# A change to a kernel

A Trainium2 kernel in raw Bass. Each change is traced through the code before it is run; then its result is given, and at the end why.

## The inputs

The reference program's inputs, by name, type and shape:

~~~text
x: float32 [3125, 128]
src: int32 [50000]
dst: int32 [50000]
edge_attr_32: float32 [50000, 32]
L0_gnn_W1: float32 [512, 128]
L0_gnn_b1: float32 [512]
L0_gnn_W2: float32 [128, 512]
L0_gnn_b2: float32 [128]
L1_gnn_epsilon: float32 [1]
L1_gnn_We: float32 [32, 128]
L1_gnn_be: float32 [128]
L1_gnn_W1: float32 [128, 128]
L1_gnn_b1: float32 [128]
L1_gnn_g1: float32 [128]
L1_gnn_beta1: float32 [128]
L1_gnn_W2: float32 [128, 128]
L1_gnn_b2: float32 [128]
L1_gnn_g2: float32 [128]
L1_gnn_beta2: float32 [128]
L2_gnn_W1: float32 [128, 128]
L2_gnn_b1: float32 [128]
L2_gnn_W2: float32 [128, 128]
L2_gnn_b2: float32 [128]
L3_gnn_Mw: float32 [3, 128, 256]
L3_gnn_Mb: float32 [3, 128]
L3_gnn_Uw: float32 [3, 128, 1664]
L3_gnn_Ub: float32 [3, 128]
L3_gnn_bn_g: float32 [3, 128]
L3_gnn_bn_b: float32 [3, 128]
L3_gnn_mix_w: float32 [3, 128, 128]
L3_gnn_mix_b: float32 [3, 128]
L3_gnn_ln_g: float32 [3, 128]
L3_gnn_ln_b: float32 [3, 128]
~~~

## The kernel

This version passes the check below. Parts that the changes do not touch are left out, as marked.

~~~python
from contextlib import ExitStack
import numpy as np
import concourse.bass as bass
from concourse import mybir
F32 = mybir.dt.float32
BF16 = mybir.dt.bfloat16
F16 = mybir.dt.float16
I32 = mybir.dt.int32
ALU = mybir.AluOpType
ACT = mybir.ActivationFunctionType
AX = mybir.AxisListType
RMAX = bass.bass_isa.ReduceOp.max
ds = bass.ds
P = 128
N = 3125
E = 50000
D = 128
NB = -(-N // P)
NP = NB * P
HID = 512
HC = HID // P
AE = 33
WD = 64
NW = NP // WD
# ... lines 25 to 30 stand in the diff
ROUND = 12582912.0
BN_EPS = 1e-5
CB = 512
NCB = -(-NP // CB)
LT = 768
LC = 512
TW = 3
TC = 4
EC = 9
ET = 3
EG = -(-(-(-E // P)) // EC)
NT = -(-(-(-E // P)) // ET)
EL = -(-E // P) - EC * (EG - 1)
ETURNS = [NB // 3, (EG - 2 - 3 * (NB // 3)) // 3]
assert EG - 2 == 3 * sum(ETURNS) and -(-E // P) <= TC * P
EP0 = 3 * EC
V_X3, V_LAYER = 18, 5
S_X3, S_LAYER = 6, 2
MM3 = 5 * NB + 7
# ... lines 50 to 81 left out
def gnn_kernel(nc, ins, out):
# ... lines 83 to 88 left out
    with ExitStack() as ctx:
        def sb(name, shape, dt):
            return ctx.enter_context(nc.sbuf_tensor(name, shape, dt))
        def sem(name):
            return ctx.enter_context(nc.semaphore(name))
# ... lines 94 to 103 left out
        deg = sb("deg", [P, NB], F32)
# ... lines 105 to 108 left out
        d_self = sb("d_self", [P, NB], F32)
        root = sb("root", [P, NB], F32)
        dinv = sb("dinv", [P, NB], F32)
        rdeg = sb("rdeg", [P, NB], F32)
        log4 = sb("log4", [P, NB], F32)
        inv4 = sb("inv4", [P, NB], F32)
        ones = sb("ones", [P, P], F32)
        end_idx = sb("end_idx", [P, NB], I32)
        end_f = sb("end_f", [P, NB], F32)
        some = sb("some", [P, NB], F32)
# ... lines 119 to 176 left out
        sums = sbb("sums", [P, NW], F32)
        most = sbb("most", [P, 2], F32)
# ... lines 179 to 192 left out
        cum = sbb("cum", [P, NB + 1], F32)
        bctx.close()
        hs = sb("hs", [P, NB, 6, D], BF16)
        slab = [sb(f"slab{i}", [P, NB * P], BF16) for i in range(3)]
        slab_rest = sb("slab_rest", [P, NB * P], BF16)
        agg = sb("agg", [P, NB, D], F32)
# ... lines 199 to 211 left out
        ends = hs[:].rearrange("p b s f -> p (b s f)").bitcast(F32)[:, 0:NB * 2 * D].rearrange(
            "p (b s f) -> p b s f", b=NB, s=2)
        own_max = hs[:].rearrange("p b s f -> p (b s f)").bitcast(F32)[:, NB * 2 * D:NB * 3 * D].rearrange(
# ... lines 215 to 253 left out
        s_part0 = sem("s_part0")
# ... lines 255 to 259 left out
        s_before = sem("s_before")
        s_most = sem("s_most")
# ... lines 262 to 290 left out
        s_mid = sem("s_mid")
        s_hs = sem("s_hs")
# ... lines 293 to 298 left out
        s_trc = sem("s_trc")
        s_mm = sem("s_mm")
        s_res = sem("s_res")
        s_xt = sem("s_xt")
        s_xc = sem("s_xc")
        s_gm = sem("s_gm")
        s_g = sem("s_g")
        s_mix_now = sem("s_mix_now")
        s_shifted = sem("s_shifted")
        s_mix_row = sem("s_mix_row")
        s_ones16 = sem("s_ones16")
        s_mixed = sem("s_mixed")
        s_leak = sem("s_leak")
        s_rstd = sem("s_rstd")
        s_leaked = sem("s_leaked")
        s_added = sem("s_added")
        s_norm = sem("s_norm")
        s_hid = sem("s_hid")
        s_hidr = sem("s_hidr")
# ... lines 318 to 323 stand in the diff
        s_merged = sem("s_merged")
        s_y = sem("s_y")
        s_e = sem("s_e")
        s_grp = sem("s_grp")
        s_bu = sem("s_bu")
        s_ab = sem("s_ab")
        s_a_out = sem("s_a_out")
        s_gat = [sem(f"s_gat{i}") for i in range(RING)]
        s_run = sem("s_run")
        s_idx = sem("s_idx")
        s_last_turned = sem("s_last_turned")
        s_carry_t = sem("s_carry_t")
        s_carry_back = sem("s_carry_back")
        s_carry = sem("s_carry")
        s_carry_mm = sem("s_carry_mm")
        s_own = sem("s_own")
        s_sel = sem("s_sel")
        s_sel_turned = sem("s_sel_turned")
        s_sel_copy = sem("s_sel_copy")
# ... lines 343 to 365 left out
        def bank(i):
            return psum[:, i * 512:(i + 1) * 512]
# ... lines 368 to 379 left out
        def beside_edges(eng, c, body, group, normal=None, unroll=False, opening=None):
            first, before = (3 * sum(ETURNS[0:c]), sum(ETURNS[0:c]))
            def turn(i, edges, past):
                for s in range(3):
# ... lines 384 to 387 left out
                    elif body is not None:
                        body(3 * i + s, s, i)
                    if edges:
                        group(3 * i + (first + s), s, i + before, EC)
# ... lines 392 to 401 left out
            if c == 1:
                group(EG - 2, 0, sum(ETURNS), EC)
                group(EG - 1, 1, sum(ETURNS), EL)
# ... lines 405 to 407 left out
                elif body is not None or normal is not None:
# ... lines 409 to 416 left out
        def _(sp):
# ... lines 418 to 433 left out
            def counts(c, n):
                sp.wait_ge(s_spmm, NB * c + 3)
                sp.sem_inc(s_past, 1)
# ... lines 437 to 465 left out
            sp.wait_ge(s_rows, V_X3)
            sp.dma_start(x3_dram, x[:]).then_inc(s_x3, 16)
            for l in range(LAYERS):
                for i in range(NG):
                    sp.wait_ge(s_g, NG * l + i + 1)
                    sp.dma_start(a_dram[GB * i * P:(GB * i + GB) * P, :].rearrange("(b p) f -> p b f", p=P),
                                 g[:, GB * i:GB * i + GB, :]).then_inc(s_a_out, 16)
# ... lines 473 to 481 left out
                sp.wait_ge(s_hs, 10 * l + 30)
                sp.dma_start(agg[:].rearrange("p b f -> p (b f)"), sel_dram).then_inc(s_sel_in, 16)
# ... lines 484 to 505 left out
            sp.wait_ge(s_rows, V_X3 + V_LAYER * LAYERS + 2)
# ... lines 507 to 513 left out
        def _(pool):
            pool.sem_inc(s_tile, TW)
            pool.sem_inc(s_count, 1)
            pool.sem_inc(s_part1, 2)
            pool.sem_inc(s_store0, 16)
            pool.sem_inc(s_store1, 16)
            pool.sem_inc(s_ef_mm, 3 * ET)
            pool.sem_inc(s_ef, ET)
            pool.sem_inc(s_erun, EP0)
            for slot in range(3):
                pool.sem_inc(s_eout[slot], 16)
            pool.sem_inc(s_rest_used, 1)
            pool.sem_inc(s_spmm, 3)
            pool.sem_inc(s_agg, 3)
            pool.sem_inc(s_ut, 2)
            pool.sem_inc(s_vtr, 1)
            pool.sem_inc(s_var, 4)
            pool.sem_inc(s_vturned, 1)
            pool.sem_inc(s_vmm, 1)
            pool.sem_inc(s_take, 3)
            pool.sem_inc(s_vu, 1)
            pool.sem_inc(s_grp, NG)
            for slot in range(RING):
                pool.sem_inc(s_st[slot], 16)
            pool.sem_inc(s_prime, 1)
            nc.gpsimd.memset(ones[:], 1.0).then_inc(s_node, 1)
# ... lines 540 to 552 left out
                                    base=1, pattern=[[-1, P]], channel_multiplier=1).then_inc(s_const, 1)
            nc.gpsimd.affine_select(out=corner[:], in_=identity[:], compare_op=ALU.not_equal, fill=1.0,
                                    base=1 - P, pattern=[[-P, P]], channel_multiplier=1).then_inc(s_const, 1)
            pool.wait_ge(s_const, 9)
            nc.gpsimd.affine_select(out=identity[:], in_=identity[:], compare_op=ALU.not_equal, fill=1.0,
                                    base=0, pattern=[[-1, P]], channel_multiplier=1).then_inc(s_const, 1)
            nc.gpsimd.memset(far_row[:, 0:D], FAR)
            nc.gpsimd.memset(far_row[:, D:2 * D], -FAR)
            nc.gpsimd.memset(eps[:, 0:1], BN_EPS)
            nc.gpsimd.memset(eps[:, 1:2], 1e-30)
            nc.gpsimd.iota(iota_p[:], [[1, P]], base=0, channel_multiplier=0,
                           allow_small_or_imprecise_dtypes=True)
            nc.gpsimd.memset(carry_t[:, 0, 0:1], -MARK)
            nc.gpsimd.memset(carry_t[:, 1, 0:1], MARK).then_inc(s_const, 1)
            pool.wait_ge(s_row_idx, 1)
            for b in range(NB):
                nc.gpsimd.indirect_dma_start(
                    row_dst[:, b, :], None, ins["in_dst_pt"],
                    bass.IndirectOffsetOnAxis(ap=row_idx[:, b:b + 1], axis=0)).then_inc(s_row_dst, 16)
# ... lines 572 to 577 stand in the diff
            pool.wait_ge(s_end_idx, 1)
            for b in range(NB):
                nc.gpsimd.indirect_dma_start(
                    edge_sum[:, b, :], None, sums_dram,
                    bass.IndirectOffsetOnAxis(ap=end_idx[:, b:b + 1], axis=0)).then_inc(s_eends, 16)
            for l in range(LAYERS):
                pool.wait_ge(s_a_out, 16 * NG * l + 16 * NG)
                def gather(first, k):
                    slot, n = k % RING, len(cols_of(k)) if isinstance(first, int) and first == 0 else Q
                    pool.wait_ge(s_const, N_CONST)
                    pool.wait_ge(s_idx, GT * l + first + (k + 1))
                    pool.sem_inc(s_past, 1)
                    for j in range(n):
                        nc.gpsimd.indirect_dma_start(
                            rows_g[:, slot, j, :], None, a_dram,
                            bass.IndirectOffsetOnAxis(ap=idx_now[:, slot, j:j + 1], axis=0)).then_inc(s_gat[slot], 16)
                for k in range(RING):
                    gather(0, k)
                with pool.Fori(0, TURNS) as turn:
# ... lines 597 to 604 left out
                for b in range(NB):
                    nc.gpsimd.indirect_dma_start(
                        ends[:, b, :, :].rearrange("p s f -> p (s f)"), None, scan_dram,
                        bass.IndirectOffsetOnAxis(ap=end_idx[:, b:b + 1], axis=0)).then_inc(s_ends[b // GB], 16)
                for j in range(NCB):
                    at = slice(4 * j, min(NB, 4 * j + 4))
                    pool.wait_ge(s_leaked, NCB * l + j + 1)
                    nc.gpsimd.tensor_tensor(agg[:, at, :], agg[:, at, :], x[:, at, :], ALU.add).then_inc(s_added, 1)
        @block.vector
        def _(dve):
            made = [0]
            def step(ins_):
                made[0] += 1
                ins_.then_inc(s_dve, 1)
                dve.wait_ge(s_dve, made[0])
# ... lines 620 to 623 left out
            V.memset(cum[:, 0:1], 0.0)
# ... lines 625 to 628 left out
            V.tensor_scalar(in_use[:], lane[:], float(NW), None, ALU.is_lt)
            dve.wait_ge(s_places, 1)
            V.tensor_scalar(upto[:], places[:, 0:P], lane[:, 0:1], None, ALU.is_ge)
# ... lines 632 to 634 left out
            step(V.tensor_reduce(bounds[:], passed[:], AX.X, ALU.add))
            step(V.tensor_tensor(steps[:], bounds[:, 1:2], bounds[:, 0:1], ALU.subtract))
# ... lines 637 to 646 left out
            step(V.tensor_tensor(since[:], until[:], steps[:], ALU.subtract))
            step(V.scalar_tensor_tensor(offset[:], since[:], float(TW), bounds[:, 0:1], ALU.mult, ALU.subtract))
            V.tensor_scalar(minus_offset[:], line_ones[:, 0:P], offset[:, 0:1], -1.0, ALU.mult, ALU.mult)
            step(V.tensor_scalar(chosen_f[:], turn_of[:], since[:, 0:1], None, ALU.is_ge))
# ... lines 651 to 666 left out
            for c in range(TC):
                last = V.tensor_scalar(pick[:, c, :], tile_at[:], lane[:, 0:1], float(c * P), ALU.subtract,
# ... lines 669 to 672 left out
            V.tensor_copy(ranges[:, 1:NW + 1], bank(1)[:, P:P + NW]).then_inc(s_ranges, 1)
            V.tensor_copy(last_now[:, 0:1], dst_pt[:, T - 1:T])
            step(V.tensor_scalar(last_now[:, 1:2], dst_pt[:, T - 1:T], -float(KEYS), None, ALU.add))
            dve.wait_ge(s_const, 5)
            for k in range(2):
                ins_ = V.tensor_scalar(row_below[:, k * KEYS:(k + 1) * KEYS], key_row[:], last_now[:, k:k + 1], None,
                                       ALU.is_ge)
            ins_.then_inc(s_row_below, 1)
            dve.wait_ge(s_ranges, 1)
            turns = dve.value_load(ranges[0:1, NW:NW + 1], min_val=1, max_val=LT // TW)
            dve.wait_ge(s_row_count, 1)
            step(V.tensor_scalar(row_f[:], bank(0)[:, 0:NB], float(P - 1), None, ALU.min))
            V.tensor_copy(row_idx[:], row_f[:]).then_inc(s_row_idx, 1)
            dve.wait_ge(s_tables, 1)
            with dve.Fori(0, turns) as i:
                for j in range(TW):
                    at = (TW * i + j).with_bounds(min_val=0, max_val=LT - 1)
                    dve.wait_ge(s_tile, TW * i + (j + 1))
                    V.tensor_scalar(onehot_lane[:, j, :], lane_row[:], lane_at[:, ds(at, 1)], None, ALU.is_equal)
                    V.tensor_scalar(onehot_key[:, j, :], key_row[:], key_at[:, ds(at, 1)], None,
                                    ALU.is_equal).then_inc(s_oh, 1)
# ... lines 694 to 699 stand in the diff
            step(V.tensor_copy(mask_pt[:], prev_pt[:]))
            V.tensor_tensor(mask_pt[:], dst_ptf[:], mask_pt[:], ALU.is_equal)
            step(V.tensor_tensor(last_f[:, 0, :], last_f[:, 0, :], last_f[:, 1, :], ALU.is_equal))
# ... lines 703 to 714 stand in the diff
            def flat(tile):
                return tile[:].rearrange("p b f -> p (b f)")
            groups_done = [0]
            def by_groups(op):
                for b in range(NB):
                    ins_ = op(b)
                    if b % GB == GB - 1:
                        ins_.then_inc(s_group, 1)
# ... lines 723 to 739 stand in the diff
                return tile[:, ds(b, 1), :].rearrange("p a f -> p (a f)")
            def edge_chain(e, slot, use, n):
                for j in range(n):
                    before = esum[:, slot, j - 1, :] if j else esum[:, (slot - 1) % 3, EC - 1, :]
                    if j % ET == 0:
                        dve.wait_ge(s_prime, 1)
                        dve.wait_ge(s_ef, ET * e + (ET + j // ET + 1))
                    dve.wait_ge(s_prime, 1)
                    dve.wait_ge(s_erun, EC * e + (EP0 + j))
                    V.scalar_tensor_tensor(esum[:, slot, j, :], before, same[:, ds(EC * e + j, 1)],
                                           esum[:, slot, j, :], ALU.mult, ALU.add).then_inc(s_erun, 1)
            def normal_rows(i, part, n=3):
                now = slice(3 * i, 3 * i + n)
                if part == 3:
                    dve.wait_ge(s_fin, 4 * (3 * i + n) + finished[0])
                    for k in range(n):
                        last = V.bn_aggr(row(mv, 3 * i + k), row(stats, 3 * i + k))
                    last.then_inc(s_ln_stats, 1)
                elif part == 0:
                    dve.wait_ge(s_ln_std, i + 1)
                    V.reciprocal(rstd[:, now], std[:, now]).then_inc(s_ln_rstd, 1)
                    dve.wait_ge(s_ln_rstd, i + 1)
                    for k in range(n):
                        last = V.tensor_scalar(row(x, 3 * i + k), row(agg, 3 * i + k), row(mv, 3 * i + k)[:, 0:1],
                                               rstd[:, ds(3 * i + k, 1)], ALU.subtract, ALU.mult)
                    last.then_inc(s_ln_x, 1)
                elif part == 1:
                    dve.wait_ge(s_ln_hi, i + 1)
                    V.tensor_tensor(agg[:, now, :], x[:, now, :], hs[:, now, 3, :], ALU.subtract).then_inc(s_ln_rest, 1)
                else:
                    dve.wait_ge(s_ln_mid, i + 1)
                    V.tensor_tensor(hs[:, now, 5, :], agg[:, now, :], hs[:, now, 4, :], ALU.subtract).then_inc(s_ln_lo, 1)
# ... lines 772 to 775 left out
            def gather_sums(c, *finish, behind=None, late=0):
                def take(b, slot, turn):
                    dve.wait_ge(s_spmm, NB * c + b + 4)
                    V.tensor_reduce(row(agg, b), bank(slot)[:, 0:3 * D].rearrange("p (s f) -> p f s", s=3),
                                    AX.X, ALU.add).then_inc(s_agg, 1)
                    dve.wait_ge(s_agg, NB * c + b + 4)
                    for j, next_step in enumerate(finish):
                        if j:
                            dve.wait_ge(s_fin, len(finish) * b + (finished[0] + j))
                        next_step(b, row(agg, b)).then_inc(s_fin, 1)
                if c == 0:
                    beside_edges(dve, c, take, edge_chain)
                elif c == 1:
# ... lines 789 to 805 left out
            def layer_norm(source, stds):
                if source is not None:
                    for b in range(NB):
                        last = V.bn_stats(stats[:, b, :], source[:, b, :])
                    step(last)
                for b in range(NB):
                    last = V.bn_aggr(mv[:, b, :], stats[:, b, :])
                last.then_inc(s_rows, 1)
                dve.wait_ge(s_std, stds)
                step(V.reciprocal(rstd[:], std[:]))
            def normalized(target, source):
                return lambda b: V.tensor_scalar(target[:, b, :], source[:, b, :], mv[:, b, 0:1], rstd[:, b:b + 1],
                                                 ALU.subtract, ALU.mult)
            def chunk_stats(source, i):
                return V.bn_stats(cstats[:, i, :], source[:, i * CB:min(N, (i + 1) * CB)])
            def batch_norm(gamma, beta, stds):
                V.bn_aggr(cmv[:], cstats[:].rearrange("p a b -> p (a b)")).then_inc(s_rows, 1)
                dve.wait_ge(s_std, stds)
                step(V.reciprocal(cscale[:], cstd[:]))
                step(V.tensor_tensor(cscale[:], cscale[:], gamma, ALU.mult))
                step(V.tensor_tensor(cshift[:], cmv[:, 0:1], cscale[:], ALU.mult))
                V.tensor_tensor(cshift[:], beta, cshift[:], ALU.subtract).then_inc(s_rows, 1)
            def results(base, n, take):
# ... lines 829 to 836 stand in the diff
            V.tensor_tensor(std[:], end_f[:], deg[:], ALU.subtract)
            step(V.tensor_scalar(end_f[:], end_f[:], float(EP), -1.0, ALU.min, ALU.add))
            step(V.tensor_scalar(pk[:], end_f[:], -float((T - 1) // 2), 1.0 / T, ALU.add, ALU.mult))
            step(V.tensor_scalar(pk[:], pk[:], ROUND, None, ALU.add))
            step(V.tensor_scalar(pk[:], pk[:], -ROUND, None, ALU.add))
            step(V.scalar_tensor_tensor(std[:], pk[:], float(T), std[:], ALU.mult, ALU.subtract))
            V.scalar_tensor_tensor(pk[:], std[:], 0.5, pk[:], ALU.is_ge, ALU.mult)
            step(V.tensor_scalar(end_f[:], end_f[:], -float(EP), None, ALU.add))
# ... lines 845 to 852 stand in the diff
            dve.wait_ge(s_store1, 16 * NB + 16)
            dve.wait_ge(s_zero_row, 16)
            V.tensor_scalar(same, mask_pt[:], -1.0, None, ALU.is_ge)
            V.tensor_scalar(same_turn[:], mask_turn[:, 0, :], -1.0, None, ALU.is_ge)
# ... lines 857 to 863 stand in the diff
            dve.sem_inc(s_sel, 1)
            dve.sem_inc(s_rows, 1)
# ... lines 866 to 872 stand in the diff
                        lambda b, rows: V.scalar_tensor_tensor(rows, rows, 0.0, row(x, b), ALU.max, ALU.add),
                        lambda b, rows: V.bn_stats(row(stats, b), rows))
            dve.sem_inc(s_rows, 2)
            dve.wait_ge(s_eends, 16 * NB)
            def result_of(base, r, take):
                dve.wait_ge(s_mm, base + (r + 1))
                take(r, bank(3 + r % 3)[:, P:2 * P]).then_inc(s_res, 1)
                dve.wait_ge(s_res, base + (r + 1))
            def first_hidden(b):
                r = b - 3
                if r >= 0:
                    result_of(NB, r, lambda r, ps: V.tensor_scalar(blk(ft, r), ps, cols[:, 0:1], None, ALU.add))
                    if r % (CB // P) == CB // P - 1 or r == NB - 1:
                        ins_ = chunk_stats(ft, r // (CB // P))
                        if r == NB - 1:
                            step(ins_)
            gather_sums(2, plus(edge_sum),
                        lambda b, rows: V.scalar_tensor_tensor(rows, row(x, b), one_eps[:, 0:1], rows,
                                                               ALU.mult, ALU.add),
                        behind=first_hidden, late=3)
            dve.sem_inc(s_rows, 1)
            batch_norm(cols[:, 1:2], cols[:, 2:3], 3)
            for i in range(NCB):
                c = slice(i * CB, min(NP, (i + 1) * CB))
# ... lines 897 to 903 left out
            for b in range(NB):
                dve.wait_ge(s_mm, 2 * NB + NCB + b + 1)
                V.tensor_tensor(agg[:, b, :], bank(4 + b % 2)[:, 0:D], x[:, b, :], ALU.add).then_inc(s_res, 1)
                dve.wait_ge(s_res, 2 * NB + NCB + b + 1)
                last = V.bn_stats(stats[:, b, :], agg[:, b, :])
            step(last)
            layer_norm(None, 5)
            by_groups(normalized(x, agg))
            split(2, x, 0)
            ahead = NB // 3 + 1
            def leaky_and_split(b):
# ... lines 915 to 920 left out
                if 0 <= r < NB:
                    dve.wait_ge(s_ln_hi, ahead + r + 1)
                    V.tensor_tensor(agg[:, r, :], g[:, r, :], hs[:, r, 3, :], ALU.subtract).then_inc(s_ln_rest, 1)
                r = b - 5
                if 0 <= r < NB:
                    dve.wait_ge(s_ln_mid, ahead + r + 1)
                    V.tensor_tensor(hs[:, r, 5, :], agg[:, r, :], hs[:, r, 4, :], ALU.subtract).then_inc(s_ln_lo, 1)
            gather_sums(3, plus(x), times(rdeg), behind=leaky_and_split, late=5)
            dve.wait_ge(s_ln_lo, ahead + NB)
            dve.sem_inc(s_r1, NG)
            dve.sem_inc(s_hs, NG)
            dve.sem_inc(s_rows, 2)
            def layer_out(b):
                r = b - 3
                if 0 <= r < NB:
                    result_of(4 * NB + NCB, r, lambda r, ps: V.tensor_tensor(agg[:, r, :], ps, rows3[:, 2, :], ALU.add))
                    step(V.tensor_tensor(agg[:, r, :], agg[:, r, :], x[:, r, :], ALU.add))
                    step(V.bn_stats(stats[:, r, :], agg[:, r, :]))
                    V.bn_aggr(mv[:, r, :], stats[:, r, :]).then_inc(s_ln_stats, 1)
                r = b - 4
                if 0 <= r < NB:
                    dve.wait_ge(s_ln_std, ahead + r + 1)
                    step(V.reciprocal(rstd[:, r:r + 1], std[:, r:r + 1]))
                    V.tensor_scalar(x[:, r, :], agg[:, r, :], mv[:, r, 0:1], rstd[:, r:r + 1], ALU.subtract,
# ... lines 945 to 947 left out
            dve.sem_inc(s_rows, 3)
            lrows, lcols = weights["L3_rows"], weights["L3_cols"]
            def take_g(l, i):
                dve.wait_ge(s_gm, NG * l + i + 1)
                at = 2048 + 1024 * (i % 2)
                V.tensor_copy(flat(g)[:, GB * D * i:GB * D * (i + 1)], psum[:, at:at + GB * D]).then_inc(s_g, 1)
# ... lines 954 to 965 left out
            for l in range(LAYERS):
# ... lines 967 to 972 left out
                V.tensor_copy(cstats[:, 0, 0:1], dinv[:, 0:1]).then_inc(s_rows, 1)
                V.tensor_tensor(ft[:], flat(g), flat(g), ALU.mult).then_inc(s_rows, 1)
                dve.wait_ge(s_rows, told(2))
                split(2 * l + 4, g, 0)
                split(2 * l + 5, ft[:].rearrange("p (b f) -> p b f", b=NB), 3)
                dve.wait_ge(s_lw, 16 * len(LATER) * l + 16 * len(LATER))
                dve.wait_ge(s_ab, NB * l + NB)
                def both_sums(b, odd):
                    n = NB * l + b
                    dve.wait_ge(s_spmm, n + (NB * 5 + 4))
                    for k in range(2):
                        last = V.tensor_reduce(var_tmp[:, k, :], bank(2 + 2 * odd + k)[:, 0:3 * D].rearrange(
                            "p (s f) -> p f s", s=3), AX.X, ALU.add)
                    last.then_inc(s_agg, 1)
                def variances(b):
# ... lines 988 to 997 left out
                    V.tensor_tensor(var_tmp[:, 3, :], var_tmp[:, 1, :], var_tmp[:, 2, :], ALU.subtract).then_inc(
# ... lines 999 to 1002 left out
                def take_part(b):
# ... lines 1004 to 1008 left out
                    V.scalar_tensor_tensor(u0, ps[:, D:2 * D], log4[:, ds(b, 1)], u0, ALU.mult, ALU.add).then_inc(
                        s_take, 1)
                    dve.wait_ge(s_take, 3 * n + 4)
                    V.scalar_tensor_tensor(u0, ps[:, 2 * D:3 * D], inv4[:, ds(b, 1)], u0, ALU.mult,
# ... lines 1013 to 1017 left out
                def columns(turn, k):
# ... lines 1019 to 1026 left out
                    for j in range(n):
# ... lines 1028 to 1039 left out
                        V.scalar_tensor_tensor(at[:, D:2 * D], before[:, D:2 * D], mark, rows,
                                               ALU.subtract, ALU.min).then_inc(s_run, 1)
# ... lines 1042 to 1072 left out
                def merge(i, part):
                    at = slice(GB * i, GB * i + GB)
                    if part == 0:
                        dve.wait_ge(s_own, PAIRS * l + min(PAIRS, (GB * i + GB + 1) // 2))
                        dve.wait_ge(s_ends[i], 16 * GB * l + 16 * GB)
                        V.tensor_tensor(ends[:, at, 0, :], ends[:, at, 0, :], own_max[:, at, :], ALU.max)
                    elif part == 1:
# ... lines 1080 to 1086 left out
                for i in range(PAIRS):
                    at = slice(2 * i, min(NB, 2 * i + 2))
# ... lines 1089 to 1095 left out
                for b in range(NB):
                    if b == GB:
                        take_part(NB - 1)
                        dve.wait_ge(s_vu, NB * l + (NB + 1))
                    if b % GB < 4 and b // GB + 1 < NG:
                        merge(b // GB + 1, b % GB)
# ... lines 1102 to 1105 left out
                    step(V.scalar_tensor_tensor(u, ps[:, D:2 * D], log4[:, b:b + 1], blk(ft2, b), ALU.mult, ALU.add))
                    step(V.scalar_tensor_tensor(u, ps[:, 2 * D:3 * D], inv4[:, b:b + 1], u, ALU.mult, ALU.add))
# ... lines 1108 to 1121 left out
                step(V.tensor_tensor(row_rest, row_sum, row_hi, ALU.subtract))
                step(V.tensor_copy(row_mid, row_rest))
                step(V.tensor_tensor(row_lo, row_rest, row_mid, ALU.subtract))
# ... lines 1125 to 1128 left out
                def stats_of(j):
                    dve.wait_ge(s_added, NCB * l + j + 1)
                    for b in range(4 * j, min(NB, 4 * j + 4)):
                        ins_ = V.bn_stats(stats[:, b, :], agg[:, b, :])
                    return ins_
                for j in range(NCB):
                    at = slice(4 * j, min(NB, 4 * j + 4))
                    rows, ps = agg[:, at, :], bank(j)[:, 0:(at.stop - at.start) * D].rearrange("p (b f) -> p b f", f=D)
# ... lines 1137 to 1143 left out
                last.then_inc(s_rows, 1)
                dve.wait_ge(s_std, S_LAYER * l + (S_X3 + 2))
                step(V.reciprocal(rstd[:], std[:]))
# ... lines 1147 to 1149 left out
                def on_group(k):
                    return lrows[:, k:k + 1, :].to_broadcast([P, GB, D])
                for i in range(NG + 3):
                    now, past = slice(GB * i, GB * i + GB), slice(GB * i - GB, GB * i)
                    if i < NG:
                        dve.wait_ge(s_norm, NG * l + i + 1)
                        scaled = told_by(V.tensor_tensor(agg[:, now, :], agg[:, now, :], on_group(3), ALU.mult))
                    if 1 <= i <= NG:
                        dve.wait_ge(s_e, NG * l + i)
                        V.scalar_tensor_tensor(x[:, past, :], g[:, past, :], -1.0, agg[:, past, :], ALU.add,
                                               ALU.max).then_inc(s_grp, 1)
                    if i < NG:
                        dve.wait_ge(s_dve, scaled)
                        shifted = told_by(V.tensor_tensor(agg[:, now, :], agg[:, now, :], on_group(4), ALU.add))
                    if i < NG:
                        dve.wait_ge(s_dve, shifted)
                        V.tensor_scalar(g[:, now, :], agg[:, now, :], 0.0, None, ALU.min).then_inc(s_y, 1)
# ... lines 1167 to 1170 left out
            step(V.tensor_tensor(flat(agg), flat(g), flat(x), ALU.add))
            layer_norm(agg, S_X3 + S_LAYER * LAYERS + 1)
            by_groups(normalized(x, agg))
        @block.scalar
        def _(act):
# ... lines 1176 to 1189 left out
            with act.Fori(0, NB) as b:
                for h in range(2):
# ... lines 1192 to 1197 left out
                    A.activation(half(part_now[0], h), now, ACT.Copy,
                                 accum_out=sums[:, ds(2 * b + h, 1)]).then_inc(s_part0, 1)
# ... lines 1200 to 1204 left out
                    if h == 0:
# ... lines 1206 to 1208 left out
                        for k in range(2):
                            last = A.activation(below[:, k, :], rows, ACT.Relu, bias=node[:, k, ds(b, 1)], scale=-1.0,
                                                accum_out=above[:, k, ds(b, 1)])
                        last.then_inc(s_count, 1)
                act.wait_ge(s_part0, 2 * b + 2)
# ... lines 1214 to 1216 left out
            def split(n, source, at, groups=None, between=None):
                for i in range(NG):
                    group = slice(GB * i, GB * i + GB)
                    if groups is not None:
                        act.wait_ge(s_group, groups + (i + 1))
                    A.copy(hs[:, group, at, :], source[:, group, :]).then_inc(s_hi, 1)
                    if between:
                        between()
                for i in range(NG):
                    group = slice(GB * i, GB * i + GB)
                    act.wait_ge(s_r1, NG * n + (i + 1))
                    A.copy(hs[:, group, at + 1, :], agg[:, group, :]).then_inc(s_mid, 1)
                    if between:
                        between()
# ... lines 1231 to 1233 left out
                    if b >= 2:
                        act.wait_ge(s_mm, mms + (b - 1))
                    A.copy(turned[:, b % 2, 0:width], bank(b % 2)[:, 0:width]).then_inc(s_trc, 1)
            def edge_features(e, slot, use, n):
                act.wait_ge(s_prime, 1)
                act.wait_ge(s_eout[slot], 16 * use + 16)
                act.wait_ge(s_prime, 1)
                act.wait_ge(s_erun, EC * e + (EP0 - 2 * EC + 1))
                for q in range(-(-n // ET)):
                    m = min(ET, n - ET * q)
                    act.wait_ge(s_prime, 1)
                    act.wait_ge(s_ef_mm, ET * e + (3 * ET + q + 1))
                    A.activation(esum[:, slot, ET * q:ET * q + m, :].rearrange("p j f -> p (j f)"),
                                 bank(5 + q)[:, 0:m * D], ACT.Relu).then_inc(s_ef, 1)
                act.wait_ge(s_prime, 1)
                act.wait_ge(s_erun, EC * e + (EP0 + n))
                act.dma_start(sums_dram[0:EP, :].rearrange("(p t) f -> p t f", p=P)[:, ds(EC * e, n), :],
                              esum[:, slot, 0:n, :]).then_inc(s_eout[slot], 16)
# ... lines 1252 to 1262 stand in the diff
            for i in range(NB + 1):
                if i < NB:
                    act.wait_ge(s_tr, i + 1)
                    if i >= 2:
                        act.wait_ge(s_hid, i - 1)
                    A.copy(turned[:, i % 2, 0:D], bank(i % 2)[:, 0:D]).then_inc(s_trc, 1)
                if i >= 1:
                    b = i - 1
                    act.wait_ge(s_hid, b + 1)
                    if b >= 2:
                        act.wait_ge(s_mm, b - 1)
                    for k in range(HC):
                        last = A.activation(hidden[:, b % 2, k, :], bank(2 + b % 2)[:, k * P:(k + 1) * P], ACT.Relu,
                                            bias=weights["L0_b1"][:, k:k + 1])
                    last.then_inc(s_hidr, 1)
            act.wait_ge(s_rows, 4)
            sel_groups = [0]
            def copy_sel():
                i = sel_groups[0]
                if i < NG:
                    act.wait_ge(s_sel_turned, i + 1)
                    at = 1024 * (i % 2)
                    A.copy(ft[:, GB * P * i:GB * P * (i + 1)], psum[:, at:at + GB * P]).then_inc(s_sel_copy, 1)
                sel_groups[0] += 1
            def normal_rows(i, part, n=3):
                now = ds(3 * i, n)
                if part == 0:
                    act.wait_ge(s_ln_stats, i + 1)
                    A.activation(std[:, now], mv[:, now, 1:2].rearrange("p b s -> p (b s)"), ACT.Sqrt,
                                 bias=eps[:, 0:1]).then_inc(s_ln_std, 1)
                    act.wait_ge(s_ln_x, i + 1)
                    A.copy(hs[:, now, 3, :], x[:, now, :]).then_inc(s_ln_hi, 1)
                elif part == 1:
                    act.wait_ge(s_ln_rest, i + 1)
                    A.copy(hs[:, now, 4, :], agg[:, now, :]).then_inc(s_ln_mid, 1)
            split(1, g, 0, between=copy_sel)
# ... lines 1299 to 1303 left out
            act.sem_inc(s_std, 1)
# ... lines 1305 to 1320 left out
            act.wait_ge(s_rows, 9)
            for i in range(7):
                c = slice(i * 512, min(NP, (i + 1) * 512))
                A.activation(ft[:, c], ft[:, c], ACT.Relu, bias=cshift[:, 0:1], scale=cscale[:, 0:1]).then_inc(s_z, 1)
            root_of(10, cstd[:], cmv[:, 1:2], 0)
            act.wait_ge(s_rows, 11)
            for b in range(NB):
                if b >= 2:
                    act.wait_ge(s_mm, 2 * NB + 7 + b - 1)
                A.activation(turned[:, b % 2, 0:D], ft2[:, b * P:(b + 1) * P], ACT.Relu, bias=cshift[:, 0:1],
                             scale=cscale[:, 0:1]).then_inc(s_trc, 1)
            root_of(12, std[:], mv[:, :, 1], 0)
            split(2, x, 0, groups=NG)
            ahead = NB // 3 + 1
            for i in range(NB + 3):
# ... lines 1336 to 1338 left out
                if 0 <= r < NB:
                    act.wait_ge(s_ln_x, ahead + r + 1)
                    A.copy(hs[:, r, 3, :], g[:, r, :]).then_inc(s_ln_hi, 1)
                r = i - 3
                if r >= 0:
                    act.wait_ge(s_ln_rest, ahead + r + 1)
                    A.copy(hs[:, r, 4, :], agg[:, r, :]).then_inc(s_ln_mid, 1)
            act.sem_inc(s_hi, NG)
            act.sem_inc(s_mid, NG)
            for i in range(NB + 2):
# ... lines 1349 to 1351 left out
                if r >= 0:
                    act.wait_ge(s_ln_stats, ahead + r + 1)
                    A.activation(std[:, r:r + 1], mv[:, r, 1:2], ACT.Sqrt, bias=eps[:, 0:1]).then_inc(s_ln_std, 1)
            act.sem_inc(s_std, 1)
            def copy_xt(l, i):
                act.wait_ge(s_xt, NG * l + i + 1)
                at = 1024 * (i % 2)
                A.copy(ft2[:, GB * P * i:GB * P * (i + 1)], psum[:, at:at + GB * P]).then_inc(s_xc, 1)
            for i in range(NG):
                copy_xt(0, i)
            for l in range(LAYERS):
# ... lines 1363 to 1374 left out
                act.wait_ge(s_rows, told(1))
                split(2 * l + 4, g, 0, between=take_bu)
                act.wait_ge(s_rows, told(2))
                split(2 * l + 5, ft[:].rearrange("p (b f) -> p b f", b=NB), 3, between=take_bu)
                assert taken[0] == NB
                def deviations(b):
# ... lines 1381 to 1383 left out
                    A.activation(std_now[:], var_now[:], ACT.Sqrt, bias=eps[:, 1:2]).then_inc(s_std_now, 1)
# ... lines 1385 to 1410 left out
                for j in range(NCB):
                    at = slice(4 * j, min(NB, 4 * j + 4))
                    act.wait_ge(s_mixed, NCB * l + j + 1)
                    A.mul(agg[:, at, :], bank(j)[:, 0:(at.stop - at.start) * D].rearrange("p (b f) -> p b f", f=D),
                          0.01).then_inc(s_leak, 1)
                root_of(told(5), std[:], mv[:, :, 1], 0)
                A.activation(cstd[:], ones[:, 0:1], ACT.Exp)
                act.wait_ge(s_rstd, l + 1)
                def normalize(i):
                    for b in range(GB * i, GB * i + GB):
                        last = A.activation(agg[:, b, :], agg[:, b, :], ACT.Identity, bias=minus_mean[:, b:b + 1],
# ... lines 1422 to 1425 left out
                for i in range(NG):
                    at = slice(GB * i, GB * i + GB)
# ... lines 1428 to 1437 left out
        def _(pe):
# ... lines 1439 to 1466 left out
            regs = [pe.alloc_register(f"start_{w}") for w in range(NW + 1)]
            pe.wait_ge(s_ranges, 1)
            for lo in range(0, NW + 1, 26):
                part = slice(lo, min(NW + 1, lo + 26))
# ... lines 1471 to 1482 left out
            def without_first_part(b, h):
                pe.wait_ge(s_prime, 1)
                pe.wait_ge(s_part0, 2 * b + h)
# ... lines 1486 to 1504 left out
            for w in range(NW):
                hi = start_of(w + 1)
                window(w // 2, w % 2, lo, hi, w == 0)
                lo = hi
            pe.wait_ge(s_part1, NW + 1)
            pe.wait_ge(s_cum, 1)
            T_.matmul(bank(0)[:, 0:NB], shift[:], cum[:, 1:NB + 1], start=True, stop=False)
            T_.matmul(bank(0)[:, 0:NB], corner[:], cum[:, 0:NB], start=False, stop=True).then_inc(s_before, 1)
            without_first_part(NB, 0)
            def sums(c, n):
                flag = pe.value_load(overflow[0:1, 0:1], min_val=0, max_val=1)
                def one(b, slot, turn, halves=None):
                    pe.wait_ge(s_slab[slot], 16 * (SLABS[slot] * c + turn) + 16)
                    pe.wait_ge(s_agg, NB * c + b + 1)
                    count_products(pe, [bank(slot)], [3 if c in (2, 4) else 0], slab[slot], range(NB - 1), flag, c, b,
                                   slot, halves)
                def first():
                    one(0, 0, 0, n)
                return one, first
            def count_products(pe, banks, ats, counts, ks, flag, c, b, slot=0, halves=None):
                for k in ks:
# ... lines 1526 to 1531 stand in the diff
                        T_.matmul(ps[:, 0:3 * D], counts[:, k * P:(k + 1) * P],
                                 hs[:, k, at:at + 3, :].rearrange("p s f -> p (s f)"), start=(k == 0), stop=False,
                                 skip_group_check=True)
                with pe.If(flag > 0):
                    pe.wait_ge(s_prime, 1)
                    pe.wait_ge(s_slab_rest, 16 * (NB * c + b) + 16)
                    for k in range(NB):
                        for ps, at in zip(banks, ats):
                            mm = T_.matmul(ps[:, 0:3 * D], slab_rest[:, k * P:(k + 1) * P],
                                          hs[:, k, at:at + 3, :].rearrange("p s f -> p (s f)"), start=False,
                                          stop=False, skip_group_check=True)
                    mm.then_inc(s_rest_used, 1)
                if c == 2:
                    pe.wait_ge(s_prime, 1)
                    pe.wait_ge(s_sel_now, b + 1)
                    T_.matmul(banks[0][:, 0:D], hidden[:, 0, slot, :], ecarry[:], start=False, stop=False,
                              skip_group_check=True)
                k = NB - 1
                for ps, at in zip(banks, ats):
                    mm = T_.matmul(ps[:, 0:3 * D], counts[:, k * P:(k + 1) * P],
                                  hs[:, k, at:at + 3, :].rearrange("p s f -> p (s f)"), start=False, stop=True,
# ... lines 1553 to 1562 left out
            def turn(b, source, trcs):
                if b >= 2:
                    pe.wait_ge(s_trc, trcs + (b - 1))
                T_.transpose(bank(b % 2)[:, 0:P], source[:, b, :], identity[:]).then_inc(s_tr, 1)
            def turned_products(source, trcs, ress, product):
                for i in range(NB + 1):
                    if i < NB and source is not None:
                        turn(i, source, trcs)
# ... lines 1571 to 1576 left out
            def with_products(c, one, first, trcs, ress, product):
                for b in range(NB + 2):
                    if b == 0 and first:
                        first()
                    elif b < NB:
                        one(b, b % 3, b // 3)
                    if 1 <= b <= NB:
# ... lines 1584 to 1587 left out
                        T_.transpose(bank(3 + r % 3)[:, 0:P], agg[:, r, :], identity[:]).then_inc(s_tr, 1)
# ... lines 1589 to 1594 left out
            pe.wait_ge(s_rows, 1)
            pe.wait_ge(s_w, 16 * (1 + len(ONCE)))
            pe.wait_ge(s_rows, 2)
            pe.wait_ge(s_we3, 16)
            one, first = sums(0, 0)
            beside_edges(pe, 0, one, edge_products, opening=first)
            pe.wait_ge(s_rows, 3)
            for i in range(NB + 2):
                if i < NB:
                    turn(i, agg, 0)
# ... lines 1605 to 1623 left out
            for i in range(NG):
                if i >= 2:
                    pe.wait_ge(s_sel_copy, i - 1)
                for j in range(GB):
                    at, b = 1024 * (i % 2) + j * P, GB * i + j
# ... lines 1629 to 1631 left out
            one, first = sums(1, 1)
# ... lines 1633 to 1641 left out
            with_products(2, sums(2, 0)[0], None, NB, NB,
                          lambda ps, t: T_.matmul(ps, weights["L1_W1"][:], t, start=True, stop=True,
                                                  skip_group_check=True))
            for i in range(7):
                c = slice(i * 512, min(NP, (i + 1) * 512))
# ... lines 1647 to 1651 left out
            pe.wait_ge(s_rows, 11)
            turned_products(None, 2 * NB, 2 * NB + 7, lambda ps, t: T_.transpose(ps[:, 0:P], t, identity[:]))
            with_products(3, *sums(3, 2), 3 * NB, 3 * NB + NCB, from_rows(weights["L2_W1"][:], D))
            with_products(4, *sums(4, 3), 4 * NB, 4 * NB + NCB, from_rows(weights["L2_W2"][:], D))
            for l in range(LAYERS):
# ... lines 1657 to 1660 left out
                def turn_x(i):
                    if l:
                        pe.wait_ge(s_grp, NG * l + (i + 1))
                    else:
                        pe.wait_ge(s_ln_x, NB // 3 + 1 + NB + GB * (i + 1))
# ... lines 1666 to 1669 left out
                    for j in range(GB):
                        at = 1024 * (i % 2) + j * P
                        mm = T_.transpose(psum[:, at:at + P], x[:, GB * i + j, :], identity[:])
                    mm.then_inc(s_xt, 1)
                def source_part(k):
# ... lines 1675 to 1677 left out
                    for j in range(GB):
                        at, b = 2048 + 1024 * (k % 2) + j * D, GB * k + j
# ... lines 1680 to 1695 left out
                pe.wait_ge(s_hs, 10 * l + 30)
# ... lines 1697 to 1733 left out
                for i in range(PAIRS):
                    if i >= 4:
                        pe.wait_ge(s_own, PAIRS * l + i - 3)
                    for j in range(min(2, NB - 2 * i)):
                        mm = T_.matmul(bank(2 + i % 4)[:, j * 2 * D:(j + 1) * 2 * D], agg[:, 2 * i + j, :], carry[:],
# ... lines 1739 to 1744 left out
                for i in range(NB + 2):
                    if i < NB:
                        if i % GB == 0:
                            pe.wait_ge(s_merged, NG * l + (i // GB + 1))
# ... lines 1749 to 1768 left out
                pe.wait_ge(s_rows, told(4))
# ... lines 1770 to 1802 left out
        at = attr.reshape(AE, P, T)[:, :, j::ET].transpose(0, 2, 1)
# ... lines 1804 to 1855 left out
~~~

## The check

Each version is built for the chip and then run in the instruction-level simulator with its race detector on. The run must end, and the outputs must be finite and agree with the reference within bounds. A version can fail by a data race, a semaphore race, a deadlock, NaN or inf, wrong values, a read of memory that it has not written, or a refusal by the build. The simulator fills memory that was never written with NaN and refuses most reads of bytes that still belong to an earlier tile.

## Change 1, to the kernel above

~~~diff
--- before.py
+++ after.py
@@ -25,6 +25,7 @@
 KEYS = NB * WD
 LAYERS = 3
 GB = 5
+LOW = 3
 NG = NB // GB
 FAR = -3.0e38
 MARK = 1.5e38
@@ -318,6 +319,9 @@
         s_rows = sem("s_rows")
         s_group = sem("s_group")
         s_std = sem("s_std")
+        s_low = sem("s_low")
+        s_top = sem("s_top")
+        s_log = sem("s_log")
         s_x3 = sem("s_x3")
         s_lm = sem("s_lm")
         s_lw = sem("s_lw")
@@ -572,6 +576,12 @@
             pool.wait_ge(s_most, 1)
             nc.gpsimd.partition_all_reduce(most[:, 1:2], most[:, 0:1], P, RMAX).then_inc(s_flag, 1)
             pool.wait_ge(s_flag, 2)
+            for n in range(2):
+                for i in range(LOW):
+                    group = slice(GB * i, GB * i + GB)
+                    pool.wait_ge(s_mid, NG * n + (i + 1))
+                    nc.gpsimd.tensor_tensor(hs[:, group, 2, :], agg[:, group, :], hs[:, group, 1, :],
+                                            ALU.subtract).then_inc(s_low, 1)
             for slot in range(3):
                 pool.wait_ge(s_eout[slot], 16 * (1 + len(range(slot, EG, 3))))
             pool.wait_ge(s_zero_row, 16)
@@ -694,6 +704,12 @@
             dve.wait_ge(s_count, NB + 1)
             step(V.tensor_tensor(count[:], above[:, 0, :], above[:, 1, :], ALU.subtract))
             V.scalar_tensor_tensor(cum[:, 1:NB + 1], row_f[:], float(T), count[:], ALU.mult, ALU.add).then_inc(s_cum, 1)
+            dve.wait_ge(s_before, 1)
+            step(V.tensor_tensor(deg[:], cum[:, 1:NB + 1], bank(0)[:, 0:NB], ALU.subtract))
+            step(V.tensor_scalar(d_self[:], deg[:], 1.0, None, ALU.add))
+            V.tensor_scalar(some[:], deg[:], 0.5, None, ALU.is_ge).then_inc(s_rows, 1)
+            dve.wait_ge(s_part0, NW)
+            V.tensor_reduce(most[:, 0:1], sums[:], AX.X, ALU.max).then_inc(s_most, 1)
             dve.wait_ge(s_last, 16)
             V.tensor_copy(last_f[:], last_rows[:])
             V.tensor_copy(dst_ptf[:], dst_pt[:])
@@ -703,12 +719,8 @@
             V.tensor_scalar(mask_pt[:], mask_pt[:], MARK, -MARK, ALU.mult, ALU.add)
             V.tensor_scalar(mask_turn[:, 0, :], last_f[:, 0, :], MARK, -MARK, ALU.mult, ALU.add)
             step(V.tensor_scalar(mask_turn[:, 1, :], last_f[:, 0, :], -MARK, MARK, ALU.mult, ALU.add))
-            dve.wait_ge(s_part0, NW)
-            V.tensor_reduce(most[:, 0:1], sums[:], AX.X, ALU.max).then_inc(s_most, 1)
             dve.wait_ge(s_flag, 1)
             V.tensor_scalar(overflow[:], most[:, 1:2], 256.0, None, ALU.is_ge).then_inc(s_flag, 1)
-            dve.wait_ge(s_before, 1)
-            step(V.tensor_tensor(deg[:], cum[:, 1:NB + 1], bank(0)[:, 0:NB], ALU.subtract))
             step(V.tensor_copy(end_f[:], cum[:, 1:NB + 1]))
             def blk(tile, b):
                 return tile[:, b, :] if len(tile.shape) == 3 else tile[:, b * P:(b + 1) * P]
@@ -723,17 +735,21 @@
                 groups_done[0] += NG
                 dve.wait_ge(s_group, groups_done[0])
                 dve.sem_inc(s_rows, 1)
-            def split(n, source, at):
+            def split(n, source, at, skipped=0):
                 for i in range(NG):
                     group = slice(GB * i, GB * i + GB)
                     dve.wait_ge(s_hi, NG * n + (i + 1))
                     V.tensor_tensor(agg[:, group, :], source[:, group, :], hs[:, group, at, :],
                                     ALU.subtract).then_inc(s_r1, 1)
-                for i in range(NG):
+                for i in range(skipped, NG):
                     group = slice(GB * i, GB * i + GB)
                     dve.wait_ge(s_mid, NG * n + (i + 1))
                     V.tensor_tensor(hs[:, group, at + 2, :], agg[:, group, :], hs[:, group, at + 1, :],
-                                    ALU.subtract).then_inc(s_hs, 1)
+                                    ALU.subtract).then_inc(s_top if skipped else s_hs, 1)
+                if skipped:
+                    dve.wait_ge(s_low, skipped * n + skipped)
+                    dve.wait_ge(s_top, (NG - skipped) * (n + 1))
+                    dve.sem_inc(s_hs, NG)
                 dve.wait_ge(s_hs, NG * n + NG)
             finished = [0]
             def row(tile, b):
@@ -829,8 +845,6 @@
                 for b in range(n):
                     dve.wait_ge(s_mm, base + (b + 1))
                     take(b, bank(4 + b % 2)).then_inc(s_res, 1)
-            step(V.tensor_scalar(d_self[:], deg[:], 1.0, None, ALU.add))
-            V.tensor_scalar(some[:], deg[:], 0.5, None, ALU.is_ge).then_inc(s_rows, 1)
             cols, rows3 = weights["L1_cols"], weights["rows"]
             dve.wait_ge(s_w, 16 * (1 + len(ONCE)))
             V.tensor_scalar(one_eps[:], cols[:, 6:7], 1.0, None, ALU.add)
@@ -845,8 +859,6 @@
             step(V.tensor_tensor(end_f[:], end_f[:], some[:], ALU.mult))
             V.tensor_scalar(end_idx[:], end_f[:], float(EP), None, ALU.add).then_inc(s_end_idx, 1)
             dve.wait_ge(s_std, 1)
-            step(V.tensor_scalar(log4[:], log4[:], 0.25, None, ALU.mult))
-            V.reciprocal(inv4[:], log4[:])
             V.reciprocal(rdeg[:], d_self[:])
             step(V.reciprocal(dinv[:], root[:]))
             dve.wait_ge(s_store0, 16 * NB + 16)
@@ -857,7 +869,10 @@
             V.memset(ecarry_t[:, 0:1], 0.0)
             step(V.memset(esum[:, 2, EC - 1, :], 0.0))
             by_groups(lambda b: V.tensor_scalar(g[:, b, :], x[:, b, :], dinv[:, b:b + 1], None, ALU.mult))
-            split(0, g, 0)
+            split(0, g, 0, skipped=LOW)
+            dve.wait_ge(s_log, 1)
+            step(V.tensor_scalar(log4[:], log4[:], 0.25, None, ALU.mult))
+            V.reciprocal(inv4[:], log4[:])
             gather_sums(0, plus(g), times(dinv),
                         lambda b, rows: V.tensor_scalar(ft2[:, ds(b * P, P)], iota_p[:], pk[:, ds(b, 1)], None,
                                                         ALU.is_equal))
@@ -866,7 +881,7 @@
             results(0, NB, lambda b, ps: V.tensor_scalar(g[:, b, :], ps[:, 0:D], dinv[:, b:b + 1], None, ALU.mult))
             dve.wait_ge(s_res, NB)
             dve.sem_inc(s_rows, 1)
-            split(1, g, 0)
+            split(1, g, 0, skipped=LOW)
             gather_sums(1, plus(g),
                         lambda b, rows: V.scalar_tensor_tensor(rows, rows, dinv[:, ds(b, 1)], rows3[:, 0, :],
                                                                ALU.mult, ALU.add),
@@ -1252,11 +1267,11 @@
             def root_of(rows, target, source, e):
                 act.wait_ge(s_rows, rows)
                 A.activation(target, source, ACT.Sqrt, bias=eps[:, e:e + 1]).then_inc(s_std, 1)
+            act.wait_ge(s_rows, 1)
+            A.activation(root[:], d_self[:], ACT.Sqrt).then_inc(s_std, 1)
+            A.activation(log4[:], d_self[:], ACT.Ln, bias=ones[:, 0:1]).then_inc(s_log, 1)
             act.wait_ge(s_flag, 2)
             act.dma_start(scan_dram[EP:EP + 1, :], far_row[:]).then_inc(s_far, 16)
-            act.wait_ge(s_rows, 1)
-            A.activation(log4[:], d_self[:], ACT.Ln, bias=ones[:, 0:1])
-            A.activation(root[:], d_self[:], ACT.Sqrt).then_inc(s_std, 1)
             split(0, g, 0, groups=0)
             beside_edges(act, 0, None, edge_features)
             cols = weights["L1_cols"]
@@ -1526,6 +1541,10 @@
                     if halves is not None and k % GB == 0:
                         if c == 4:
                             pe.wait_ge(s_ln_lo, NB // 3 + 1 + k + GB)
+                        elif c < 2 and k // GB < LOW:
+                            pe.wait_ge(s_low, LOW * halves + k // GB + 1)
+                        elif c < 2:
+                            pe.wait_ge(s_top, (NG - LOW) * halves + k // GB - LOW + 1)
                         else:
                             pe.wait_ge(s_hs, NG * halves + k // GB + 1)
                     for ps, at in zip(banks, ats):
~~~

### Trace

1. Hunks in order.
- `LOW = 3` is a new constant, beside NG = 25 // 5 = 5.
- `s_low`, `s_top` and `s_log` are new semaphores.
- Pool: after `s_flag` 2, six `tensor_tensor` write `hs[:, group, 2, :]` for groups 0 to 2, n = 0 and 1, with `s_low`.
- DVE: deg, `d_self`, `some` (`s_rows` 1) and `most` (`s_most`) move up, ahead of the `s_last` wait. The old `most` and deg lines go.
- DVE `split` gains `skipped`, `s_top`, and a bulk `sem_inc(s_hs, NG)`.
- The old `d_self`/`some` lines go. The `log4` scaling and `inv4` move behind split(0).
- Split(0) and split(1) take `skipped=LOW`.
- ACT: the root and log activations move before the `s_flag` wait and swap order. The log carries `s_log`.
- PE: the waits for c < 2 become `s_low`/`s_top`.

2. DVE moved block. Could `dve.wait_ge(s_before, 1)` now block something that PE needs? PE's matmul needs `s_part1` at 51 and `s_cum`; `s_cum` comes from the DVE line just above. Between the new and old positions stand only the `s_last` wait and the mask arithmetic, which raise nothing except `s_dve`. So the early wait withholds nothing. `s_part0` at NW = 50 comes from ACT's 25 trips of two, whose printed waits do not depend on the masks.

3. Data in that block. `cum` is written without `step`, and deg reads it. The Trainium skill's Vector page says that a same-engine read-after-write needs a semaphore. Here `s_cum` gates the PE matmul, and its `s_before` gates deg, so the write is complete. deg and `d_self` are each stepped. `some` is read by `end_f * some`, many stepped instructions later. `most` reads `sums` after all 50 `s_part0`. `end_f` still copies `cum` after that.

4. An earlier `s_rows` 1: who passes sooner? PE's `pe.wait_ge(s_rows, 1)` is followed by `s_w` and then `s_rows` 2, which comes from `by_groups` on `g`, after `overflow` and both mask tensors. `sums(0, 0)`, with its `value_load(overflow...)`, comes after that. Bank 0 is reused by c = 0 only after `s_rows` 2, when deg has read it. SP's lines 418 to 465 are partly left out; whether one of them waits for `s_rows` 1 is not visible, and nothing is concluded from them.

5. ACT. Sqrt reads `d_self` behind `s_rows` 1; `d_self` was stepped before `some` signalled. The log reads `ones[:, 0:1]` as bias, and the removed cover was `s_flag` 2. Is `ones` written by then? It is Pool's first memset. DVE waited for `s_const` 5, raised by later Pool instructions, before `s_rows` 1. The Trainium skill says that each Q7 core takes its instructions in order and that completion needs all eight cores, so a later instruction's completion covers the memset. That closes the question. `root` and `log4` are allocated before `bctx.close()` with `sb`, so the early writes do not touch the reused area. The `scan_dram` DMA and split(0)'s writes of `hs` remain behind `s_flag` 2.

6. `log4`. Root alone now raises `s_std` to 1, and DVE's `wait_ge(s_std, 1)` precedes only `rdeg` and `dinv`. The log's completion is no longer implied by it; `dve.wait_ge(s_log, 1)` stands directly before the scaling. `inv4` follows a `step`. The printed uses of `log4` and `inv4` are in the later layers. No printed reader lies between the old and new positions.

7. Pool, n = 0. It waits for `s_mid` 1, 2, 3. ACT raises these after copying `agg` to `hs[..., 1, :]`, and ACT waited for `s_r1` from DVE. So both inputs are complete. The output is bf16 from fp32 and bf16, all in SBUF; Pool touches no PSUM. The kernel already issues this instruction on Pool with ADD in fp32, and DVE used the same mixed operands. Elementwise work computes in fp32 by the skill, so the values keep their meaning.

8. Is `hs` slot 2 still covering live temporaries? Pool's write follows `s_mid` from ACT, which follows `s_r1` from DVE, which follows the end of DVE's set-up and ACT's `s_flag` 2. PE's reads of `cum` ended at `s_before`. Pool's own `most` work ended before `overflow` could signal. The chain is at least as late as ACT's own slot-0 write.

9. Counts. DVE in split(0) writes groups 3 and 4, so `s_top` = 2. It waits for `s_low` 3 and `s_top` 2, then adds 5 to `s_hs` and waits for 5. Split(1): `s_low` 6, `s_top` 4, `s_hs` 10. Split(2) then waits for 15 from 10, and PE's c = 3 with halves 2 waits for 11 onward, as before. Can the bulk increment race with a wait? Only DVE raises `s_hs`, in its own order, after all previous increments were waited for.

10. PE, c = 0, halves 0: k = 0, 5, 10 wait for `s_low` 1, 2, 3; k = 15, 20 wait for `s_top` 1, 2. k = 24 lies in group 4, already covered. c = 1, halves 1: `s_low` 4, 5, 6 and `s_top` 3, 4. Each semaphore has one producing engine. `s_low` n also implies ACT's slots 0 and 1 of that group. c = 2 passes halves as None; c = 4 takes its own branch first.

11. Overwrites. Can Pool's n = 1 write reach `hs` while c = 0 products read it? Pool waits for `s_mid` 6, ACT for `s_r1` 6, and DVE issues that after `results(0, ...)` and `s_res` NB, whose inputs depend on every c = 0 product. Can `gather_sums` overwrite `agg` while Pool reads it? DVE's `wait_ge(s_low, skipped * n + skipped)` sits before the end of split, so all three Pool reads are done. The remaining groups are read by DVE itself, awaited through `s_top`. ACT's next write to slot 1 is also behind that chain.

12. Deadlock through Pool's order. It now sits at `s_mid` 6 before the `s_eout` waits, the `end_idx` wait and the edge gathers. Who needs those gathers? DVE's `s_eends` wait comes after `gather_sums(1)`. PE, ACT and DVE in pass 0 and split(1) show no wait on a Pool product from after the loop. ACT's split(1) runs `copy_sel`, fed by PE transposes of `ft2`. Pool previously sat at the final edge store, still later, so no circle forms. At `s_flag` 2 the producers are `partition_all_reduce` and `overflow`, both upstream.

13. Semaphore budget: three more against the 256 on the core, of which some are reserved; the total cannot be formed because RING and many lines are left out.

14. Weighing. No fault follows from the printed lines. The riskiest new access is Pool's write of `hs` slot 2 and its read of `agg` beside DVE; `s_mid` orders its start, and DVE's `s_low` wait and PE's `s_low` waits order its end. The residual doubt is an unseen SP wait on the earlier `s_rows` 1. The forecast is that the version passes.

Verdict before the run: it passes the check (chance of passing: 83 in 100).

### Result

The version passed the check. It also gave the right result on a Trainium2 chip.

## Why change 1 passed

A near version failed with a semaphore race:

~~~text
SemaphoreRace: PE (I-16631) waits for semaphore $167 s_hs >= 1, which can be met by DVE (I-3024) (incremented it to 1) and also by DVE (I-3028) (incremented it to 5): on hardware the wait may pass after either.
~~~

From that version to this one:

~~~diff
--- before.py
+++ after.py
@@ -321,4 +321,5 @@
         s_std = sem("s_std")
         s_low = sem("s_low")
+        s_top = sem("s_top")
         s_log = sem("s_log")
         s_x3 = sem("s_x3")
@@ -745,8 +746,9 @@
                     dve.wait_ge(s_mid, NG * n + (i + 1))
                     V.tensor_tensor(hs[:, group, at + 2, :], agg[:, group, :], hs[:, group, at + 1, :],
-                                    ALU.subtract).then_inc(s_hs, 1)
+                                    ALU.subtract).then_inc(s_top if skipped else s_hs, 1)
                 if skipped:
                     dve.wait_ge(s_low, skipped * n + skipped)
-                    dve.sem_inc(s_hs, skipped)
+                    dve.wait_ge(s_top, (NG - skipped) * (n + 1))
+                    dve.sem_inc(s_hs, NG)
                 dve.wait_ge(s_hs, NG * n + NG)
             finished = [0]
@@ -1543,5 +1545,5 @@
                             pe.wait_ge(s_low, LOW * halves + k // GB + 1)
                         elif c < 2:
-                            pe.wait_ge(s_hs, NG * halves + k // GB - LOW + 1)
+                            pe.wait_ge(s_top, (NG - LOW) * halves + k // GB - LOW + 1)
                         else:
                             pe.wait_ge(s_hs, NG * halves + k // GB + 1)
~~~

The weak place is the bulk `dve.sem_inc(s_hs, NG)` in `split`. It runs on the sequencer, and the Trainium skill's PSUM page says that the sequencer waits only until earlier instructions are dispatched, not until they complete. So a sequencer increment issued after a `tensor_tensor`, with no wait or drain between, says nothing about that write.

The near version let the `tensor_tensor` of groups 3 and 4 raise `s_hs` once each and then ran `dve.sem_inc(s_hs, skipped)`, which is 3, with no wait on those two writes. PE waited for the same semaphore: `NG * halves + k // GB - LOW + 1` is 1 at k = 15. The message names that wait, met by I-3024 (to 1) or by I-3028 (to 5). They are likely the first of the two `tensor_tensor` writes and the bulk increment, since 1 + 1 + 3 = 5. Had the 3 landed first, PE could have read group 3 of slot 2 unwritten.

Here those writes raise `s_top`, which nothing else raises, and PE waits on it for c < 2. `dve.wait_ge(s_top, (NG - skipped) * (n + 1))` stands before the bulk increment, so `s_hs` goes from 0 to 5 to 10 with the writes finished, and no wait of PE for c < 2 looks at it. The deciding rule is the message's own, that different increments can meet one wait; the skill page gives its physical reason.

The trace in hindsight. The forecast was right. Steps 9 and 10 decided it: `s_top` is awaited before `s_hs` is raised, and PE waits on `s_low` and `s_top`, each raised by one engine.

Step 2 is false in "stand only the `s_last` wait and the mask arithmetic": the old deg line stood also behind the `s_flag` 1 wait and `overflow`, which raises `s_flag`. Its conclusion holds, since the printed matmuls before `s_before` need only `s_part1` and `s_cum`.

Step 12 is incomplete in "It now sits at `s_mid` 6": that is the first of Pool's three waits for n = 1, and the last is for 5 + 3 = 8.

Steps 4 and 5 rested partly on left-out lines (SP, and the first `s_const` increments). The run settles the doubt about SP's waits on `s_rows` 1 for the simulator, and the chip run gave the right result.

To carry over. When a bulk sequencer increment replaces some of an engine's completion increments, check that the engine waits for its own outstanding writes, or drains, before issuing the bulk increment, above all where a consumer waits on an intermediate value of the same semaphore.
